# A change to a kernel

A Trainium2 kernel in raw Bass for eight cores. Each change is traced through the code before it is run; then its result is given, and at the end why.

## The inputs

From the reference program:

~~~python
kernel_name = 'mk_recurrent_d1_jaxref_r8_241f96'
_drawn_inputs = setup_inputs
def setup_inputs(seed: int=0):
    np.random.seed(seed)
    _w = jnp.asarray
    def _L0_attn_setup():
        import jax, jax.numpy as jnp
        import numpy as np
        H = 512
        D = H // 4
        key = jax.random.key(seed)
        k1, k2, k3, k4, k5 = jax.random.split(key, 5)
        x = jax.random.normal(k1, (4, 512, H), dtype=jnp.float32)
        s_in = 1.0 / np.sqrt(H)
        Wqkv = jax.random.normal(k2, (H, 3 * D), dtype=jnp.float32) * s_in
        bqkv = jax.random.normal(k3, (3 * D,), dtype=jnp.float32) * 0.01
        Wo = jax.random.normal(k4, (D, H), dtype=jnp.float32) * (1.0 / np.sqrt(D))
        bo = jax.random.normal(k5, (H,), dtype=jnp.float32) * 0.01
        return {'x': x, 'Wqkv': Wqkv, 'bqkv': bqkv, 'Wo': Wo, 'bo': bo}
    _L0_attn_in = _L0_attn_setup()
    def _L0_ffn_setup():
        import jax, jax.numpy as jnp
        import numpy as np
        H = 512
        I = 1792
        G = 128
        def dequant(q, s, g=G):
            O, In = q.shape
            return (q.reshape(O, In // g, g).astype(s.dtype) * s[:, :, None]).reshape(O, In)
        key = jax.random.key(seed)
        ks = jax.random.split(key, 7)
        x = jax.random.normal(ks[0], (2, 256, H), dtype=jnp.float32)
        def mk_qlinear(kq, ksc, out_d, in_d):
            q = jax.random.randint(kq, (out_d, in_d), -8, 8, dtype=jnp.int32)
            s = jax.random.uniform(ksc, (out_d, in_d // G), dtype=jnp.float32, minval=0.005, maxval=0.02)
            return (q, s)
        gate_q, gate_s = mk_qlinear(ks[1], ks[2], I, H)
        up_q, up_s = mk_qlinear(ks[3], ks[4], I, H)
        down_q, down_s = mk_qlinear(ks[5], ks[6], H, I)
        return {'x': x, 'gate_q': gate_q, 'gate_s': gate_s, 'up_q': up_q, 'up_s': up_s, 'down_q': down_q, 'down_s': down_s}
    _L0_ffn_in = _L0_ffn_setup()
    _d = {'L0_attn_x': _L0_attn_in['x'], 'L0_attn_Wqkv': _L0_attn_in['Wqkv'], 'L0_attn_bqkv': _L0_attn_in['bqkv'], 'L0_attn_Wo': _L0_attn_in['Wo'], 'L0_attn_bo': _L0_attn_in['bo'], 'L0_ffn_gate_q': _L0_ffn_in['gate_q'], 'L0_ffn_gate_s': _L0_ffn_in['gate_s'], 'L0_ffn_up_q': _L0_ffn_in['up_q'], 'L0_ffn_up_s': _L0_ffn_in['up_s'], 'L0_ffn_down_q': _L0_ffn_in['down_q'], 'L0_ffn_down_s': _L0_ffn_in['down_s']}
    _x0 = _d['L0_attn_x']
    _d['L0_attn_x'] = jax.random.normal(jax.random.fold_in(jax.random.key(seed), 1), (1, 2048, 512), dtype=_x0.dtype)
    del _x0
    return _d
def setup_inputs(seed=0):
    import zlib
    import numpy as np
    out = dict(_drawn_inputs(seed))
    spreads = {}
    factors = {'L0_attn_bo': 2.688}
    for name, (base, spread) in spreads.items():
        noise = np.random.default_rng([zlib.crc32(name.encode()), seed]).standard_normal(out[name].shape)
        drawn = base * np.exp(spread * noise) if base else spread * noise
        out[name] = jnp.asarray(drawn.astype(out[name].dtype))
    for name, factor in factors.items():
        out[name] = (out[name] * factor).astype(out[name].dtype)
    return out
~~~

## The kernel

This version passes the check below. Parts that the changes do not touch are left out, as marked.

~~~python
from contextlib import ExitStack
import concourse.bass as bass
from concourse import mybir
F32 = mybir.dt.float32
F16 = mybir.dt.float16
BF16 = mybir.dt.bfloat16
I32 = mybir.dt.int32
ALU = mybir.AluOpType
ACT = mybir.ActivationFunctionType
AX_X = mybir.AxisListType.X
AX_XY = mybir.AxisListType.XY
CORES = 8
P = 128
ROWS = 2048
OWN = ROWS // CORES
HID = 512
D = HID // 4
INNER = 1792
LN_EPS = 1e-5
HT = HID // P
OT = INNER // P
# ... lines 22 to 27 stand in the diff
POOL_NORMALISES = tuple(t for t in range(ROWS // P) if t not in ACT_NORMALISES)
KP = RT // 2
PAIRS = OT // 2
GATE_AT = 0
UP_AT = GATE_AT + OT * HT
DOWN_AT = UP_AT + OT * HT
BO_AT = DOWN_AT + HT * OT
# ... lines 35 to 44 left out
INVERSE_BITS = float((127 + 127) << 23)
# ... lines 46 to 48 left out
S_RING = 5
PV_LAG = 4
H_RING = 3
Y_RING = 4
G_RING = 3
F_RING = 5
WARM = 80
def ffn_items():
    def gate_up(u):
        return [(kind, 2 * u + b, g) for b in range(2) for g in range(HT) for kind in "gu"]
    def down(tile):
        return [("y", tile, j) for j in range(HT)]
    steps = []
    for u in range(PAIRS):
        gu = gate_up(u)
        if u == 0:
            steps.append(gu)
        elif u == 1:
            steps.append(gu + down(0) + down(1))
        elif u == 2:
            steps.append(gu)
        else:
            ys = down(2 * u - 4) + down(2 * u - 3)
            if u < PAIRS - 1:
                steps.append([item for n in range(HT) for item in gu[4 * n:4 * n + 4] + ys[2 * n:2 * n + 2]])
# ... lines 74 to 82 stand in the diff
POOL_Y = 8
FIRST_Y = 4
EARLY = FIRST_Y * HT
POOL_ADDS = (0, 1, 2, 4, 5)
AHEAD = EARLY + HT
MAIN = 2
# ... lines 89 to 95 stand in the diff
    return kind != "y" and tile in POOL_ADDS and at == HT - 1
def both_added(tile):
# ... lines 98 to 104 stand in the diff
        gate_up16 = sb("gate_up16", [P, 2 * HT, INNER], F16)
        gate16, up16 = gate_up16[:, 0:HT], gate_up16[:, HT:2 * HT]
        down16 = sb("down16", [P, OT, HID], F16)
        cols = sb("cols", [P, COLUMNS], F32)
        gate_col = cols[:, GATE_AT:UP_AT].rearrange("p (o g) -> p o g", g=HT)
        up_col = cols[:, UP_AT:DOWN_AT].rearrange("p (o g) -> p o g", g=HT)
        down_col = cols[:, DOWN_AT:BO_AT].rearrange("p (j t) -> p j t", t=OT)
        bo_col = cols[:, BO_AT:BQKV_AT]
        bqkv_col = cols[:, BQKV_AT:COLUMNS]
        gate_dq = sb("gate_dq", [P, OT, HT], F32)
        up_dq = sb("up_dq", [P, OT, HT], F32)
        down_dq = sb("down_dq", [P, HT, OT], F32)
        wqkv32 = sb("wqkv32", [P, HT, 3 * D], F32)
        wqkv16 = sb("wqkv16", [P, 2, HT, 3 * D], F16)
        wo32 = sb("wo32", [P, HID], F32)
        wo16 = sb("wo16", [P, 2, HID], F16)
        bqkv_sc = sb("bqkv_sc", [P, 3], F32)
        ident = sb("ident", [P, P], F32)
        ones16 = sb("ones16", [P, P], F16)
        shift_up = sb("shift_up", [P, P], BF16)
        absmax = sb("absmax", [P, 5], F32)
        absmax_all = sb("absmax_all", [P, 4], F32)
        ones_rows = sb("ones_rows", [4, P], F32)
# ... lines 128 to 136 stand in the diff
        attn_unscale = sb("attn_unscale", [P, 1], F32)
        act_warm = sb("act_warm", [P, 1], F32)
        xnT = sb("xnT", [P, 2, HT, ROWS], F16)
        bn6 = sb("bn6", [P, RT, 6], F32)
# ... lines 141 to 146 left out
        attnT = sb("attnT", [P, HT, OWN], F32)
        ysum = sb("ysum", [P, HT, OWN], F32)
        x_res = sb("x_res", [P, HT, OWN], F32)
        q32 = sb("q32", [P, OWN], F32)
        k32 = sb("k32", [P, 2, BANK], F32)
        q16 = sb("q16", [P, 2, OWN], F16)
        k16 = sb("k16", [P, 2, ROWS], F16)
        v16 = sb("v16", [P, 2, RT, D + 1], F16)
# ... lines 155 to 157 left out
        neg_max = sb("neg_max", [P, OWN], F16)
        p16 = sb("p16", [P, P_RING, 2, 2, OWN], F16)
        inv_sum = sb("inv_sum", [P, QT], F32)
        o_norm = sb("o_norm", [P, QT, D], F32)
        o16 = sb("o16", [P, 2, OWN], F16)
        with ExitStack() as rows_scope:
            x_rows = sb("x_rows", [P, RT, HID], F32, rows_scope)
        g32 = sb("g32", [P, G_RING, 2, OWN], F32)
        u32 = sb("u32", [P, G_RING, 2, OWN], F32)
        silu32 = sb("silu32", [P, 2, OWN], F32)
        h32 = sb("h32", [P, 2, 2, OWN], F32)
        h16 = sb("h16", [P, H_RING, 2, 2, OWN], F16)
        y_part = sb("y_part", [P, Y_RING, HT, OWN], F32)
        bank = [ctx.enter_context(nc.psum_tensor(f"bank{b}", [P, BANK], F32)) for b in range(8)]
# ... lines 172 to 174 left out
        ffn_ps, silu_ps = (bank[3], bank[4], bank[0], bank[1], bank[2]), bank[5]
        names = """weights_landed wo_landed scales_landed residual_landed gate_up_landed gate_up_rest_landed
            down_landed out_stored ident_zeroed ident_ready ones_ready v_ones_ready consts_ready absmax_ready absmax_turned row_max_ready row_diag_ready absmax_spread wo_absmax_ready wo_absmax_turned wo_max_ready wo_absmax_spread fit_ready wo_fit_ready w_scaled w_hi_ready wk_ready wqv_ready
            wo_hi_ready wo_ready qkv_scales_ready scales_ready stats_ready moments_ready var_ready mul_ready half_ready
            rstd_ready xn_ready xn_act_ready xn_transposed xn_hi_ready xn_lo_ready q_product
            k_product v_product q32_ready k32_ready q_hi_ready q_lo_ready
# ... lines 181 to 187 stand in the diff
        x_landed = [ctx.enter_context(nc.semaphore(f"x_landed_{c}")) for c in range(NG)]
        def drained(item):
            if drained_by_vector(item):
                return s["dve_drained"], DVE_ITEMS.index(item) + 1
            return s["act_drained"], ACT_ITEMS.index(item) + 1
        def produced(item):
            return s["ffn_product"], FFN_ITEMS.index(item) // 2 + 1
        def ffn_out(item):
            pair, half = divmod(FFN_ITEMS.index(item), 2)
            held = ffn_ps[(pair - AHEAD) % F_RING]
# ... lines 198 to 203 stand in the diff
            return ysum[:, j, :] if j in POOL_LAST else bank[6 + j % 2][:, 0:OWN]
        def scores_of(kp):
            return score_ps[kp % S_RING].rearrange("p (k q) -> p k q", q=OWN)
        def xT_at(t):
            return (0, 1, 7)[t % 3] if t < GROUPS[3][0] else t % 2
        def xT_ps(t):
            return bank[xT_at(t)].rearrange("p (i r) -> p i r", r=P)
        def early(pair):
            return FFN_ITEMS[2 * pair:2 * pair + 2]
        def tiles_of(c):
            return range(*GROUPS[c])
        def rows_of(c):
            return slice(GROUPS[c][0] * P, GROUPS[c][1] * P)
# ... lines 217 to 220 left out
        outv = outT.rearrange("(j p) r -> p j r", p=P)
        block = ctx.enter_context(nc.Block())
        @block.sync
        def _(sp):
            xv = x.rearrange("(t p) h -> p t h", p=P)
            for c in range(NG):
# ... lines 227 to 232 stand in the diff
                sp.dma_start(outv[:, j, :], x_res[:, j, :]).then_inc(s["out_stored"], 16)
            sp.wait_ge(s["out_stored"], 16 * HT)
        @block.gpsimd
        def _(pool):
# ... lines 237 to 247 left out
            nc.gpsimd.memset(ysum[:], 0.0).then_inc(s["ysum_zeroed"], 1)
            def normalise(t):
                pool.wait_ge(s["rstd_ready"], group_of(t) + 1)
                nc.gpsimd.tensor_scalar(x_rows[:, t, :], x_rows[:, t, :], x_mul[:, t:t + 1],
                                        x_add[:, t:t + 1], ALU.mult, ALU.add
                                        ).then_inc(s["xn_ready"], 1)
            def scale_w(m):
                part = slice(m * D, (m + 1) * D)
                pool.wait_ge(s["fit_ready"], 1)
                nc.gpsimd.tensor_scalar(wqkv32[:, :, part], wqkv32[:, :, part], fit[:, 0:1], 0.0,
                                        ALU.mult, ALU.add).then_inc(s["w_scaled"], 1)
            def w_lo(m, n):
                part = slice(m * D, (m + 1) * D)
                pool.wait_ge(s["w_scaled"], n - 1)
                pool.wait_ge(s["w_hi_ready"], n)
                nc.gpsimd.tensor_tensor(wqkv16[:, 1, :, part], wqkv32[:, :, part],
                                        wqkv16[:, 0, :, part], ALU.subtract).then_inc(s["wqv_ready"], 1)
            def split_q():
                pool.wait_ge(s["q32_ready"], 1)
                pool.wait_ge(s["q_hi_ready"], 1)
                nc.gpsimd.tensor_tensor(q16[:, 1, :], q32[:], q16[:, 0, :], ALU.subtract
                                        ).then_inc(s["q_lo_ready"], 1)
            def split_k(c):
                pool.wait_ge(s["k32_ready"], c + 1)
                pool.wait_ge(s["k_hi_ready"], c + 1)
                nc.gpsimd.tensor_tensor(k16[:, 1, rows_of(c)], k32[:, c % 2, 0:width(c)],
                                        k16[:, 0, rows_of(c)], ALU.subtract
                                        ).then_inc(s["k_lo_ready"], 1)
            def normalise_group(c):
                tiles = slice(*GROUPS[c])
# ... lines 278 to 283 left out
                nc.gpsimd.tensor_tensor(x_add[:, tiles], minus_mean[:, tiles], x_mul[:, tiles], ALU.mult
# ... lines 285 to 290 left out
            first, rest = slice(0, FIRST_Y * P), slice(FIRST_Y * P, INNER)
            def add_y(tile):
                js = [j for j in range(HT) if not drained_by_vector(("y", tile, j))]
                pool.wait_ge(*drained(("y", tile, js[-1])))
                if tile == 0:
                    pool.wait_ge(s["ysum_zeroed"], 1)
                else:
                    pool.wait_ge(s["y_added"], tile)
                nc.gpsimd.tensor_tensor(ysum[:, js[0]:], ysum[:, js[0]:],
                                        y_part[:, tile % Y_RING, js[0]:], ALU.add
                                        ).then_inc(s["y_added"], 1)
            def h_lo(u):
                pool.wait_ge(s["h_hi_ready"], u + 1)
                nc.gpsimd.tensor_tensor(h16[:, u % H_RING, 1], h32[:, u % 2], h16[:, u % H_RING, 0],
                                        ALU.subtract).then_inc(s["h_lo_ready"], 1)
            def add_gate_up(tile):
                for n, (kind, dst) in enumerate((("g", g32), ("u", u32))):
                    pool.wait_ge(*drained((kind, tile, HT - 1)))
                    pool.wait_ge(*drained((kind, tile, HT - 2)))
                    nc.gpsimd.tensor_tensor(dst[:, tile // 2 % G_RING, tile % 2, :],
# ... lines 311 to 316 stand in the diff
            load_weights(gate_up16[:, :, rest], gate_up_q[:, :, rest], "gate_up_rest_landed")
            scale_w(0)
            scale_w(2)
# ... lines 320 to 322 left out
            load_weights(down16[:], down_q, "down_landed")
            split_k(0)
            split_q()
            normalise_group(3)
# ... lines 327 to 332 stand in the diff
            add_gate_up(1)
            add_gate_up(2)
# ... lines 335 to 340 stand in the diff
                if u == MAIN:
                    add_gate_up(FIRST_Y)
                if u < PAIRS:
# ... lines 344 to 350 left out
            for n, j in enumerate(POOL_LAST):
                pool.wait_ge(s["final_silu"], j + 1)
                pool.wait_ge(s["attn_stored"], j + 1)
                nc.gpsimd.tensor_tensor(ysum[:, j, :], ysum[:, j, :], attnT[:, j, :], ALU.mult
                                        ).then_inc(s["final_pool_scaled"], 1)
                pool.wait_ge(s["final_pool_scaled"], n + 1)
                nc.gpsimd.tensor_tensor(x_res[:, j, :], ysum[:, j, :], x_res[:, j, :], ALU.add
                                        ).then_inc(s["final_pool_ready"], 1)
        @block.scalar
        def _(act):
            act.dma_start(wqkv32[:], wqkv.rearrange("(i p) f -> p i f", p=P)
                          ).then_inc(s["weights_landed"], 16)
            act.dma_start(cols[:], columns).then_inc(s["scales_landed"], 16)
            def xn_hi(t):
                act.wait_ge(s["xn_transposed"], t + 1)
                nc.scalar.activation(xnT[:, 0, :, t * P:(t + 1) * P],
                                     xT_ps(t), ACT.Copy
                                     ).then_inc(s["xn_hi_ready"], 1)
            def w_hi(m):
                part = slice(m * D, (m + 1) * D)
                if m == 1:
                    nc.scalar.activation(wqkv16[:, 0, :, part], wqkv32[:, :, part], ACT.Copy,
                                         scale=fit[:, 0:1]).then_inc(s["w_hi_ready"], 1)
                else:
                    act.wait_ge(s["w_scaled"], 1 if m == 0 else 2)
                    nc.scalar.activation(wqkv16[:, 0, :, part], wqkv32[:, :, part], ACT.Copy
# ... lines 377 to 405 left out
            def drain(item):
                kind, tile, at = item
                act.wait_ge(*produced(item))
                if kind == "y":
                    if tile >= Y_RING:
                        act.wait_ge(s["y_added"], tile - Y_RING + 1)
# ... lines 412 to 414 left out
                elif added_by_pool(item):
                    if tile >= Y_RING:
                        act.wait_ge(s["y_added"], tile - Y_RING + 1)
# ... lines 418 to 420 left out
                else:
                    if tile // 2 >= G_RING:
                        act.wait_ge(s["h_ready"], tile // 2 - G_RING + 1)
                    dst = (g32 if kind == "g" else u32)[:, tile // 2 % G_RING, tile % 2, :]
                    scale = (gate_dq if kind == "g" else up_dq)[:, tile, at:at + 1]
                nc.scalar.activation(dst, ffn_out(item), ACT.Copy, scale=scale
                                     ).then_inc(s["act_drained"], 1)
            def silu(u):
# ... lines 429 to 432 left out
                else:
                    act.wait_ge(*drained(("g", 2 * u + 1, HT - 1)))
                if u:
                    act.wait_ge(s["h_ready"], u)
                if u == 1:
                    act.wait_ge(*drained(early(AHEAD - 2)[1]))
                nc.scalar.activation(silu_of(u), g32[:, u % G_RING], ACT.Silu).then_inc(s["silu_done"], 1)
            def h_hi(u):
                act.wait_ge(s["h_ready"], u + 1)
                if u >= H_RING:
                    act.wait_ge(*produced(("y", 2 * (u - H_RING) + 1, HT - 1)))
# ... lines 444 to 491 left out
            for kp in range(KP):
# ... lines 493 to 501 left out
                if kp == 5:
                    act.wait_ge(s["wo_fit_ready"], 1)
                    nc.scalar.activation(wo16[:, 0, :], wo32[:], ACT.Copy, scale=fit[:, 3:4]
                                         ).then_inc(s["wo_hi_ready"], 1)
            drain_early(AHEAD - 2)
            drain_early(AHEAD - 1)
            def o_hi():
                act.wait_ge(s["o_transposed"], 1)
                nc.scalar.activation(o16[:, 0, :], tail_ps[:, 0:OWN], ACT.Identity,
                                     bias=bqkv_sc[:, 2:3]).then_inc(s["o_hi_ready"], 1)
            def store_attention(j):
                act.wait_ge(s["attn_product"], j + 1)
                src = (tail_ps, o_ps)[j // 2][:, (j % 2) * OWN:(j % 2 + 1) * OWN]
                nc.scalar.activation(attnT[:, j, :], src, ACT.Identity, scale=attn_unscale[:, 0:1],
                                     bias=bo_col[:, j:j + 1]).then_inc(s["attn_stored"], 1)
            u_last = PAIRS - 1
# ... lines 518 to 525 stand in the diff
                act.wait_ge(s["h_ready"], u_last + b + 1)
                act.wait_ge(*produced(("y", 2 * (u_last - H_RING) + 1, HT - 1)))
                nc.scalar.activation(h16[:, u_last % H_RING, 0, b], silu_of(u_last)[:, b], ACT.Copy
                                     ).then_inc(s["h_hi_ready"], 1)
            for u in range(MAIN, len(FFN_STEPS)):
                for n, item in enumerate(i for i in FFN_STEPS[u] if not drained_by_vector(i)):
                    if n == 2 and u < PAIRS:
                        silu(u - 1)
                    if n == 6 and u < PAIRS:
                        h_hi(u - 1)
                    if n == 8 and u == u_last:
                        last_silu(0)
                    if n == 2 and u == u_last + 1:
                        last_h_hi(1)
                    drain(item)
                if u == MAIN:
# ... lines 542 to 555 stand in the diff
            for n, j in enumerate(POOL_LAST):
                act.wait_ge(s["final_pool_ready"], n + 1)
                act.dma_start(outv[:, j, :], x_res[:, j, :]).then_inc(s["out_stored"], 16)
        @block.vector
        def _(dve):
            small = [0]
            def chain(op):
                small[0] += 1
                op.then_inc(s["dve_small"], 1)
                dve.wait_ge(s["dve_small"], small[0])
            def row_statistics(c, first=0, last=4):
                if first == 0:
                    dve.wait_ge(x_landed[c], 16)
                for t in tiles_of(c)[first:last]:
# ... lines 570 to 572 left out
            def moments(c):
                dve.wait_ge(s["stats_ready"], c + 1)
                for t in tiles_of(c):
                    last = nc.vector.bn_aggr(mean_var[:, t, :], bn6[:, t, :])
                last.then_inc(s["moments_ready"], 1)
                if c == 3:
                    split_v(0)
                tiles = slice(*GROUPS[c])
                dve.wait_ge(s["moments_ready"], c + 1)
                nc.vector.tensor_scalar(var_eps[:, tiles], mean_var[:, tiles, 1], X_SCALE ** -2,
                                        LN_EPS * X_SCALE ** -2, ALU.mult, ALU.add)
                nc.vector.tensor_scalar(minus_mean[:, tiles], mean_var[:, tiles, 0], -1.0, None, ALU.mult
# ... lines 585 to 588 left out
            def xn_lo(c, first=0, last=4):
                for t in tiles_of(c)[first:last]:
                    dve.wait_ge(s["xn_hi_ready"], t + 1)
                    nc.vector.tensor_tensor(xnT[:, 1, :, t * P:(t + 1) * P],
                                            xT_ps(t),
                                            xnT[:, 0, :, t * P:(t + 1) * P], ALU.subtract
                                            ).then_inc(s["xn_lo_ready"], 1)
            def split_v(c):
                dve.wait_ge(s["v_hi_ready"], c + 1)
                t0, t1 = GROUPS[c]
                nc.vector.scalar_tensor_tensor(v16[:, 1, t0:t1, 0:D],
                                               v_ps[:, 0:width(c)].rearrange("p (t d) -> p t d", d=D),
                                               qkv_unscale[:, 0:1], v16[:, 0, t0:t1, 0:D],
                                               ALU.mult, ALU.subtract).then_inc(s["v_lo_ready"], 1)
            def wk_lo():
                part = slice(D, 2 * D)
# ... lines 605 to 608 left out
            def reduce_scores(c):
                for qt in range(QT):
                    item = c * QT + qt
                    dve.wait_ge(s["max_product"], item + 1)
                    nc.vector.reduce_max(max_parts[:, qt, c:c + 1], max_ps[item % 2][:, 0:width(c)], AX_X
                                         ).then_inc(s["max_reduced"], 1)
            def accumulate(item):
                kind, tile, at = item
                dve.wait_ge(*produced(item))
                if kind == "y":
                    scale = down_dq[:, at, tile:tile + 1]
                    dst = ysum[:, at, :]
                    if drained_by_vector(("y", tile - 1, at)):
                        dve.wait_ge(*drained(("y", tile - 1, at)))
                    else:
                        dve.wait_ge(s["y_added"], tile)
                else:
                    dve.wait_ge(*drained((kind, tile, at - 1)))
                    dst = (g32 if kind == "g" else u32)[:, tile // 2 % G_RING, tile % 2, :]
                    scale = (gate_dq if kind == "g" else up_dq)[:, tile, at:at + 1]
                nc.vector.scalar_tensor_tensor(dst, ffn_out(item), scale, dst, ALU.mult, ALU.add
                                               ).then_inc(s["dve_drained"], 1)
            def make_h(u):
# ... lines 632 to 636 left out
                else:
                    dve.wait_ge(*drained(("u", 2 * u + 1, HT - 1)))
                if u >= 2:
                    dve.wait_ge(s["h_lo_ready"], u - 1)
                nc.vector.tensor_tensor(h32[:, u % 2], silu_of(u), u32[:, u % G_RING], ALU.mult
# ... lines 642 to 644 left out
                    accumulate(item)
            def powers_of_two(of):
                chain(nc.vector.tensor_scalar(bound[:, of], bound[:, of], 2.0 ** -20, None, ALU.max))
                chain(nc.vector.tensor_scalar(fit[:, of].bitcast(I32), bound[:, of].bitcast(I32),
# ... lines 649 to 654 stand in the diff
            dve.wait_ge(s["scales_landed"], 16)
            nc.vector.reduce_max(absmax[:, 1:2], bqkv_col, AX_X, apply_absolute_value=True)
            nc.vector.reduce_max(absmax[:, 2:3], gate_col, AX_XY, apply_absolute_value=True)
            nc.vector.reduce_max(absmax[:, 3:4], up_col, AX_XY, apply_absolute_value=True
# ... lines 659 to 661 left out
            nc.vector.reduce_max(row_max[:], turned_ps[0:4, :], AX_X).then_inc(s["row_max_ready"], 1)
            dve.wait_ge(s["row_max_ready"], 1)
            nc.vector.tensor_scalar(row_diag[:], ident[0:4, 0:4], row_max[:, 0:1], None, ALU.mult
# ... lines 665 to 668 left out
            chain(nc.vector.tensor_copy(absmax_all[:], spread_ps))
            nc.vector.tensor_scalar(bound[:, 2:3], absmax_all[:, 2:3], absmax_all[:, 3:4],
                                    FFN_L1 * FFN_L1, ALU.mult, ALU.mult)
            nc.vector.tensor_copy(bound[:, 0:1], absmax_all[:, 0:1])
            chain(nc.vector.scalar_tensor_tensor(bound[:, 1:2], absmax_all[:, 0:1], QKV_L1,
                                                 absmax_all[:, 1:2], ALU.mult, ALU.add))
            powers_of_two(slice(0, 3)).then_inc(s["fit_ready"], 1)
# ... lines 676 to 678 left out
            chain(nc.vector.tensor_scalar(unfit[:, 0:3].bitcast(I32), fit[:, 0:3].bitcast(I32), -1.0,
                                          INVERSE_BITS, ALU.mult, ALU.add))
            nc.vector.tensor_scalar(qkv_unscale[:], unfit[:, 0:1], fit[:, 1:2], 1.0 / X_SCALE,
                                    ALU.mult, ALU.mult)
            nc.vector.tensor_scalar(bqkv_sc[:], bqkv_col, fit[:, 1:2], None, ALU.mult
# ... lines 684 to 692 left out
            nc.vector.tensor_scalar(exp_scale[:], unfit[:, 1:2], unfit[:, 1:2], float(D) ** -0.5,
                                    ALU.mult, ALU.mult)
            nc.vector.tensor_scalar(shift_less[:], fit[:, 1:2], fit[:, 1:2],
                                    PROB_EXP * LN2 * float(D) ** 0.5, ALU.mult, ALU.mult)
            nc.vector.tensor_scalar(gate_dq[:], gate_col, 1.0 / X_SCALE, None, ALU.mult)
            nc.vector.tensor_scalar(up_dq[:], up_col, fit[:, 2:3], 1.0 / X_SCALE, ALU.mult, ALU.mult)
            nc.vector.tensor_scalar(down_dq[:], down_col, unfit[:, 2:3], None, ALU.mult
# ... lines 700 to 702 left out
            accumulate_early(1)
            split_v(2)
            accumulate_early(2)
            reduce_scores(2)
# ... lines 707 to 712 stand in the diff
            nc.vector.reduce_max(absmax[:, 4:5], wo32[:], AX_X, apply_absolute_value=True
                                 ).then_inc(s["wo_absmax_ready"], 1)
            reduce_scores(4)
            dve.wait_ge(s["scales_ready"], 1)
            dve.wait_ge(s["max_reduced"], NG * QT)
            nc.vector.reduce_max(max_col[:], max_parts[:], AX_X).then_inc(s["max_done"], 1)
            dve.wait_ge(s["max_done"], 1)
            nc.vector.tensor_scalar(max_less[:], max_col[:], shift_less[:, 0:1], -(2.0 ** -SHIFT_EXP),
                                    ALU.subtract, ALU.mult).then_inc(s["max_moved"], 1)
            dve.wait_ge(s["max_moved"], 1)
            for qt in range(QT):
                last = nc.vector.tensor_scalar(neg_max[:, qt * P:(qt + 1) * P], ident[:],
                                               max_less[:, qt:qt + 1], None, ALU.mult)
            last.then_inc(s["shift_ready"], 1)
            def fit_wo():
                dve.wait_ge(s["wo_absmax_spread"], 1)
                chain(nc.vector.tensor_copy(bound[:, 3:4], spread_ps[:, 0:1]))
                powers_of_two(slice(3, 4)).then_inc(s["wo_fit_ready"], 1)
                dve.wait_ge(s["wo_fit_ready"], 1)
                chain(nc.vector.tensor_scalar(unfit[:, 3:4].bitcast(I32), fit[:, 3:4].bitcast(I32), -1.0,
                                              INVERSE_BITS, ALU.mult, ALU.add))
                nc.vector.tensor_tensor(attn_unscale[:], unfit[:, 3:4], unfit[:, 1:2], ALU.mult)
            def wo_lo():
                dve.wait_ge(s["wo_hi_ready"], 1)
                nc.vector.scalar_tensor_tensor(wo16[:, 1, :], wo32[:], fit[:, 3:4], wo16[:, 0, :],
                                               ALU.mult, ALU.subtract).then_inc(s["wo_ready"], 1)
# ... lines 739 to 742 left out
            for kp in range(KP):
# ... lines 744 to 749 left out
                nc.vector.tensor_tensor(p16[:, kp % P_RING, 1], scores_of(kp),
                                        p16[:, kp % P_RING, 0], ALU.subtract
                                        ).then_inc(s["p_lo_ready"], 1)
                if kp == 0:
                    dve.wait_ge(s["wo_absmax_turned"], 1)
                    nc.vector.reduce_max(wo_max[:], turned_ps[0:1, :], AX_X).then_inc(s["wo_max_ready"], 1)
# ... lines 756 to 759 left out
            def normalise_o():
# ... lines 761 to 764 left out
                for qt in range(QT):
                    last = nc.vector.tensor_scalar(o_norm[:, qt, :], sums[:, qt, 0:D],
                                                   inv_sum[:, qt:qt + 1], None, ALU.mult)
                last.then_inc(s["o_scaled"], 1)
            def split_o():
                dve.wait_ge(s["o_hi_ready"], 1)
                nc.vector.scalar_tensor_tensor(o16[:, 1, :], tail_ps[:, 0:OWN], bqkv_sc[:, 2:3],
                                               o16[:, 0, :], ALU.add, ALU.subtract
                                               ).then_inc(s["o_lo_ready"], 1)
            u_last = PAIRS - 1
            def make_last_h(b):
                dve.wait_ge(s["silu_done"], u_last + b + 1)
                dve.wait_ge(*drained(("u", 2 * u_last + b, HT - 1)))
                nc.vector.tensor_tensor(silu_of(u_last)[:, b], silu_of(u_last)[:, b], u32[:, u_last % G_RING, b],
                                        ALU.mult).then_inc(s["h_ready"], 1)
            def last_h_lo(b):
                dve.wait_ge(s["h_hi_ready"], u_last + b + 1)
                nc.vector.tensor_tensor(h16[:, u_last % H_RING, 1, b], silu_of(u_last)[:, b],
                                        h16[:, u_last % H_RING, 0, b], ALU.subtract
                                        ).then_inc(s["last_h_lo_ready"], 1)
            for u in range(MAIN, len(FFN_STEPS)):
                for n, item in enumerate(i for i in FFN_STEPS[u] if drained_by_vector(i)):
                    if u == MAIN and n == 5:
                        normalise_o()
                    if n == (4 if u == MAIN else 3) and u < PAIRS:
                        make_h(u - 1)
                    if u == MAIN + 1 and n == 0:
                        split_o()
                    if u == u_last and n == 9:
# ... lines 794 to 804 stand in the diff
                nc.vector.tensor_tensor(last_silu_at(j), last_silu_at(j), attnT[:, j, :], ALU.mult
                                        ).then_inc(s["final_scaled"], 1)
                dve.wait_ge(s["residual_landed"], 16)
                dve.wait_ge(s["final_scaled"], n + 1)
                nc.vector.tensor_tensor(x_res[:, j, :], last_silu_at(j), x_res[:, j, :], ALU.add
                                        ).then_inc(s["final_ready"], 1)
        @block.tensor
        def _(pe):
            def transpose_xn(t):
# ... lines 814 to 820 left out
                for i in range(HT):
                    last = nc.tensor.transpose(bank[xT_at(t)][:, i * P:(i + 1) * P],
                                               x_rows[:, t, i * P:(i + 1) * P], ident[:])
                last.then_inc(s["xn_transposed"], 1)
# ... lines 825 to 844 left out
            def project(out, w0, rows):
                for i in range(HT):
                    for w, a in SPLITS:
                        last = nc.tensor.matmul(out, wqkv16[:, w, i, w0:w0 + D], xnT[:, a, i, rows],
# ... lines 849 to 851 left out
            def project_q():
                pe.wait_ge(s["wqv_ready"], 1)
                project(q_ps[:, 0:OWN], 0, slice(0, OWN)).then_inc(s["q_product"], 1)
# ... lines 855 to 861 left out
            def project_v(c, tiles):
# ... lines 863 to 867 left out
                for t in tiles:
                    n = t - GROUPS[c][0]
                    for i in range(HT):
                        for a, w in SPLITS:
                            last = nc.tensor.matmul(v_ps[:, n * D:(n + 1) * D],
# ... lines 873 to 876 left out
                if tiles[-1] == GROUPS[c][1] - 1:
                    last.then_inc(s["v_product"], 1)
# ... lines 879 to 890 left out
            def wait_for_pair(pair):
                for item in FFN_ITEMS[2 * pair:2 * pair + 2]:
                    pe.wait_ge(*drained(item))
            def ffn_product(item):
                kind, tile, at = item
                n = FFN_ITEMS.index(item)
                pair = n // 2
                if n % 2 == 0:
# ... lines 899 to 908 left out
                    elif pair < AHEAD:
                        wait_for_pair(pair - 2)
                    elif pair < AHEAD + F_RING:
                        if pair == AHEAD:
                            pe.wait_ge(s["gate_up_rest_landed"], 16)
                        pe.wait_ge(s["p_lo_ready"], KP - S_RING + 1 + pair - AHEAD)
# ... lines 915 to 924 stand in the diff
                    if kind == "y":
                        w = down16[:, tile, at * P:(at + 1) * P]
                        moving = h16[:, tile // 2 % H_RING, part, tile % 2, :]
                    else:
                        w = (gate16 if kind == "g" else up16)[:, at, tile * P:(tile + 1) * P]
                        moving = xnT[:, part, at, 0:OWN]
# ... lines 931 to 936 stand in the diff
            pe.wait_ge(s["ones_ready"], 2)
            keep_busy(WARM)
            pe.wait_ge(s["ident_ready"], 1)
# ... lines 940 to 999 left out
            def subtract_maximum(kp):
# ... lines 1001 to 1003 left out
                for b in range(2):
                    last = nc.tensor.matmul(score_ps[kp % S_RING][:, b * OWN:(b + 1) * OWN], shift_up[:],
                                            neg_max[:], start=False, stop=(b == 1))
                last.then_inc(s["score_product"], 1)
            def weighted_values(kp):
# ... lines 1009 to 1013 left out
                for b in range(2):
                    for qt in range(QT):
                        for n, (w, a) in enumerate(SPLITS):
                            last = nc.tensor.matmul(o_ps[:, qt * (D + 1):(qt + 1) * (D + 1)],
# ... lines 1018 to 1022 left out
                last.then_inc(s["pv_product"], 1)
            def transpose_o():
                pe.wait_ge(s["o_scaled"], 1)
                wait_for_pair(AHEAD - 1)
                for qt in range(QT):
                    last = nc.tensor.transpose(tail_ps[:, qt * P:(qt + 1) * P], o_norm[:, qt, :], ident[:])
                last.then_inc(s["o_transposed"], 1)
            def attention_out():
                pe.wait_ge(s["wo_ready"], 1)
                pe.wait_ge(s["o_lo_ready"], 1)
                for j in range(HT):
                    out = (tail_ps, o_ps)[j // 2][:, (j % 2) * OWN:(j % 2 + 1) * OWN]
                    for n, (a, b) in enumerate(SPLITS):
                        last = nc.tensor.matmul(out, wo16[:, a, j * P:(j + 1) * P], o16[:, b, :],
                                                start=(n == 0), stop=(n == 2))
                    last.then_inc(s["attn_product"], 1)
# ... lines 1039 to 1055 left out
            made = 2 * AHEAD
            for kp in range(KP - PV_LAG, KP):
                weighted_values(kp)
                if kp < KP - 2:
                    early_product(AHEAD - 2 + kp - (KP - PV_LAG))
                if KP - PV_LAG < kp < KP - 1:
                    ffn_product(FFN_ITEMS[made])
                    ffn_product(FFN_ITEMS[made + 1])
                    made += 2
            for n, item in enumerate(FFN_ITEMS):
                if n >= made:
                    ffn_product(item)
                if n == 2 * AHEAD + 17:
# ... lines 1069 to 1074 stand in the diff
    import concourse.bacc as bacc
    from concourse.bass_utils import run_bass_kernel_spmd
    def columns(a, width):
        a = np.asarray(a).reshape(-1, P, width)
        return a.transpose(1, 0, 2)
    def grouped(q):
        q = np.asarray(q)
        return q.T.reshape(-1, P, q.shape[0]).transpose(1, 0, 2)
    x = np.asarray(L0_attn_x)[0]
    per_output = np.concatenate([columns(a, width).reshape(P, -1) for a, width in (
        (L0_ffn_gate_s, HT), (L0_ffn_up_s, HT), (L0_ffn_down_s, OT), (L0_attn_bo, 1),
# ... lines 1086 to 1091 stand in the diff
    shared = {name: np.ascontiguousarray(a) for name, a in shared.items()}
    maps = []
    for core in range(CORES):
        r0 = core * OWN
        own_first = np.concatenate([x[r0:], x[:r0]])
        maps.append({"x": np.ascontiguousarray(own_first),
                     "xT": np.ascontiguousarray(x[r0:r0 + OWN].T), **shared})
# ... lines 1099 to 1101 left out
    out = nc.dram_tensor("outT", (HID, OWN), F32, kind="ExternalOutput").ap()
    build(nc, *args, out)
    result = run_bass_kernel_spmd(nc, maps, core_ids=list(range(CORES)))
    rows = [np.asarray(result.results[core]["outT"]).T for core in range(CORES)]
    return np.concatenate(rows)[None]
~~~

## The check

Each version is built for the chip and then run in the instruction-level simulator with its race detector on. The run must end, and the outputs must be finite and agree with the reference within bounds. A version can fail by a data race, a semaphore race, a deadlock, NaN or inf, wrong values, a read of memory that it has not written, or a refusal by the build. The simulator fills memory that was never written with NaN and refuses most reads of bytes that still belong to an earlier tile.

## Change 1, to the kernel above

~~~diff
--- before.py
+++ after.py
@@ -22,6 +22,8 @@
 RT = ROWS // P
 QT = OWN // P
 BANK = 512
+WHOLE = 2
+WHOLE_FROM = OT - WHOLE
 GROUPS = ((0, 2), (2, 4), (4, 8), (8, 12), (12, 16))
 NG = len(GROUPS)
 ACT_NORMALISES = (1, 3, 6, 10, 14)
@@ -74,9 +76,6 @@
             else:
                 steps.append(gu[:4] + ys[:2] + gu[4:8] + ys[2:4] + gu[8:] + ys[4:])
     steps.append(down(OT - 4) + down(OT - 3))
-    last = down(OT - 2) + down(OT - 1)
-    last.sort(key=lambda item: item[2] // 2)
-    steps.append(last)
     return steps
 FFN_STEPS = ffn_items()
 FFN_ITEMS = [item for step in FFN_STEPS for item in step]
@@ -89,7 +88,7 @@
 def drained_by_vector(item):
     kind, tile, at = item
     if kind == "y":
-        return tile >= OT - 2 or (tile > POOL_Y and at < 2)
+        return tile > POOL_Y and at < 2
     return 0 < at < (HT - 1 if tile in POOL_ADDS else HT)
 def added_by_pool(item):
     kind, tile, at = item
@@ -98,7 +97,7 @@
     return 2 * POOL_ADDS.index(tile) + 2
 DVE_ITEMS = [i for i in FFN_ITEMS if drained_by_vector(i)]
 ACT_ITEMS = [i for i in FFN_ITEMS if not drained_by_vector(i)]
-def build(nc, x, xT, wqkv, wo, columns, gate_up_q, down_q, outT):
+def build(nc, x, xT, wqkv, wo, columns, down_rows, gate_up_q, down_q, outT):
     with ExitStack() as ctx:
         def sb(name, shape, dt, scope=ctx):
             return scope.enter_context(nc.sbuf_tensor(name, shape, dt))
@@ -128,9 +127,13 @@
         row_max = sb("row_max", [4, 1], F32)
         row_diag = sb("row_diag", [4, 4], F32)
         wo_max = sb("wo_max", [1, 1], F32)
-        bound = sb("bound", [P, 4], F32)
-        fit = sb("fit", [P, 4], F32)
-        unfit = sb("unfit", [P, 4], F32)
+        bound = sb("bound", [P, 5], F32)
+        fit = sb("fit", [P, 5], F32)
+        unfit = sb("unfit", [P, 5], F32)
+        down_max = sb("down_max", [P, 1], F32)
+        y_unscale = sb("y_unscale", [P, 1], F32)
+        down32 = sb("down32", [P, WHOLE, HID], F32)
+        down_lo = sb("down_lo", [P, WHOLE, HID], F16)
         qkv_unscale = sb("qkv_unscale", [P, 1], F32)
         exp_scale = sb("exp_scale", [P, 1], F32)
         shift_less = sb("shift_less", [P, 1], F32)
@@ -181,7 +184,7 @@
             k_hi_ready k_lo_ready v_hi_ready v_lo_ready max_product max_reduced max_done max_moved
             shift_ready score_product exp_done p_hi_ready p_lo_ready pv_product
             sum_inverted o_scaled o_transposed o_hi_ready o_lo_ready
-            attn_product attn_stored last_h_lo_ready dve_small ysum_zeroed ffn_product dve_drained act_drained
+            attn_product attn_stored last_h_lo_ready down_rows_landed down_fit_ready down_fitted down_scaled down_hi_made down_lo_made y_done y_joined dve_small ysum_zeroed ffn_product dve_drained act_drained
             gu_added silu_done h_ready h_hi_ready h_lo_ready y_added final_silu final_scaled
             final_ready final_pool_scaled final_pool_ready""".split()
         s = {n: ctx.enter_context(nc.semaphore(n)) for n in names}
@@ -198,6 +201,10 @@
             if pair < AHEAD:
                 held = (bank[7], bank[6])[pair % 2] if pair < EARLY - 1 else (bank[5], bank[7])[pair % 2]
             return held[:, half * OWN:(half + 1) * OWN]
+        def whole_pair(j):
+            return len(FFN_ITEMS) // 2 + j // 2
+        def whole_out(j):
+            return ffn_ps[(whole_pair(j) - AHEAD) % F_RING][:, (j % 2) * OWN:(j % 2 + 1) * OWN]
         def silu_of(u):
             return silu_ps.rearrange("p (b r) -> p b r", r=OWN) if u else silu32[:]
         def last_silu_at(j):
@@ -227,6 +234,8 @@
                 t0, t1 = GROUPS[c]
                 sp.dma_start(x_rows[:, t0:t1, :], xv[:, t0:t1, :]).then_inc(x_landed[c], 16)
             sp.dma_start(wo32[:], wo).then_inc(s["wo_landed"], 16)
+            sp.dma_start(down32[:].rearrange("p t h -> p (t h)"), down_rows.partition_broadcast(P)
+                         ).then_inc(s["down_rows_landed"], 16)
             sp.dma_start(x_res[:], xT.rearrange("(j p) r -> p j r", p=P)).then_inc(s["residual_landed"], 16)
             for n, j in enumerate(DVE_LAST):
                 sp.wait_ge(s["final_ready"], n + 1)
@@ -311,6 +320,22 @@
                                             dst[:, tile // 2 % G_RING, tile % 2, :],
                                             y_part[:, tile % Y_RING, n, :], ALU.add
                                             ).then_inc(s["gu_added"], 1)
+            def fit_down_rows():
+                pool.wait_ge(s["down_rows_landed"], 16)
+                pool.wait_ge(s["down_fit_ready"], 1)
+                nc.gpsimd.tensor_scalar(down32[:], down32[:], fit[:, 4:5], 0.0, ALU.mult, ALU.add
+                                        ).then_inc(s["down_fitted"], 1)
+            def make_whole_down():
+                whole = down16[:, WHOLE_FROM:]
+                pool.wait_ge(s["down_landed"], 16)
+                pool.wait_ge(s["down_fitted"], 1)
+                nc.gpsimd.tensor_tensor(down32[:], whole, down32[:], ALU.mult
+                                        ).then_inc(s["down_scaled"], 1)
+                pool.wait_ge(s["down_scaled"], 1)
+                nc.gpsimd.tensor_copy(whole, down32[:]).then_inc(s["down_hi_made"], 1)
+                pool.wait_ge(s["down_hi_made"], 1)
+                nc.gpsimd.tensor_tensor(down_lo[:], down32[:], whole, ALU.subtract
+                                        ).then_inc(s["down_lo_made"], 1)
             normalise_group(0)
             load_weights(gate_up16[:, :, first], gate_up_q[:, :, first], "gate_up_landed")
             normalise_group(1)
@@ -327,6 +352,7 @@
             split_k(1)
             normalise_group(4)
             split_k(2)
+            fit_down_rows()
             split_k(3)
             add_gate_up(0)
             split_k(4)
@@ -335,6 +361,7 @@
             for kp in range(KP):
                 if kp == 2:
                     h_lo(0)
+                    make_whole_down()
             add_y(0)
             add_y(1)
             for u in range(MAIN, len(FFN_STEPS)):
@@ -518,8 +545,6 @@
             def last_silu(b):
                 act.wait_ge(*drained(("g", 2 * u_last + b, HT - 1)))
                 act.wait_ge(s["h_ready"], u_last)
-                if b:
-                    act.wait_ge(s["last_h_lo_ready"], b)
                 nc.scalar.activation(silu_of(u_last)[:, b], g32[:, u_last % G_RING, b], ACT.Silu
                                      ).then_inc(s["silu_done"], 1)
             def last_h_hi(b):
@@ -542,14 +567,14 @@
                     o_hi()
                 if u == u_last:
                     last_h_hi(0)
+                    last_silu(1)
                     store_attention(0)
-                    last_silu(1)
                 if u == u_last + 1:
                     for j in range(1, HT - 1):
                         store_attention(j)
             store_attention(HT - 1)
             for j in range(HT):
-                act.wait_ge(*drained(("y", OT - 1, j)))
+                act.wait_ge(s["y_joined"], j + 1)
                 if j == DVE_LAST[0]:
                     act.wait_ge(s["attn_stored"], HT)
                 nc.scalar.activation(last_silu_at(j), ysum[:, j, :], ACT.Silu).then_inc(s["final_silu"], 1)
@@ -649,6 +674,23 @@
                                               0x7F800000, None, ALU.bitwise_and))
                 return nc.vector.tensor_scalar(fit[:, of].bitcast(I32), fit[:, of].bitcast(I32), -1.0,
                                                SCALE_BITS, ALU.mult, ALU.add)
+            def fit_down():
+                dve.wait_ge(s["down_rows_landed"], 16)
+                chain(nc.vector.reduce_max(down_max[:], down32[:], AX_XY, apply_absolute_value=True))
+                chain(nc.vector.tensor_scalar(bound[:, 4:5], down_max[:], 8.0, None, ALU.mult))
+                powers_of_two(slice(4, 5)).then_inc(s["down_fit_ready"], 1)
+                dve.wait_ge(s["down_fit_ready"], 1)
+                chain(nc.vector.tensor_scalar(unfit[:, 4:5].bitcast(I32), fit[:, 4:5].bitcast(I32), -1.0,
+                                              INVERSE_BITS, ALU.mult, ALU.add))
+                chain(nc.vector.tensor_tensor(y_unscale[:], unfit[:, 4:5], unfit[:, 2:3], ALU.mult))
+            def join_y(j):
+                if j < 2:
+                    dve.wait_ge(*drained(("y", WHOLE_FROM - 1, j)))
+                else:
+                    dve.wait_ge(s["y_added"], WHOLE_FROM)
+                dve.wait_ge(s["y_done"], j // 2 + 1)
+                nc.vector.scalar_tensor_tensor(ysum[:, j, :], whole_out(j), y_unscale[:, 0:1], ysum[:, j, :],
+                                               ALU.mult, ALU.add).then_inc(s["y_joined"], 1)
             statistics(0)
             dve.wait_ge(s["weights_landed"], 16)
             nc.vector.reduce_max(absmax[:, 0:1], wqkv32[:], AX_XY, apply_absolute_value=True)
@@ -707,6 +749,7 @@
             xn_lo(4)
             accumulate_early(5)
             split_v(3)
+            fit_down()
             accumulate_early(6)
             reduce_scores(3)
             dve.wait_ge(s["wo_landed"], 16)
@@ -794,11 +837,13 @@
                         make_last_h(0)
                     if u == u_last and n == 12:
                         last_h_lo(0)
-                    if u == u_last + 1 and n == 2:
+                    if u == u_last + 1 and n == 1:
                         last_h_lo(1)
                     accumulate(item)
                 if u == u_last:
                     make_last_h(1)
+            for j in range(HT):
+                join_y(j)
             for n, j in enumerate(DVE_LAST):
                 dve.wait_ge(s["final_silu"], j + 1)
                 dve.wait_ge(s["attn_stored"], j + 1)
@@ -915,10 +960,7 @@
                     else:
                         wait_for_pair(pair - F_RING)
                 if kind == "y":
-                    if tile // 2 == PAIRS - 1:
-                        pe.wait_ge(s["last_h_lo_ready"], tile % 2 + 1)
-                    else:
-                        pe.wait_ge(s["h_lo_ready"], tile // 2 + 1)
+                    pe.wait_ge(s["h_lo_ready"], tile // 2 + 1)
                     if tile == 0 and at == 0:
                         pe.wait_ge(s["down_landed"], 16)
                 for part in range(2):
@@ -931,6 +973,21 @@
                     last = nc.tensor.matmul(ffn_out(item), w, moving, start=(part == 0), stop=(part == 1))
                 if n % 2:
                     last.then_inc(s["ffn_product"], 1)
+            def whole_down(tile, j):
+                n = tile - WHOLE_FROM
+                if n == 0 and j % 2 == 0:
+                    wait_for_pair(whole_pair(j) - F_RING)
+                if j == 0:
+                    pe.wait_ge(s["last_h_lo_ready"], n + 1)
+                    pe.wait_ge(s["down_lo_made"], 1)
+                out = slice(j * P, (j + 1) * P)
+                hi, lo = down16[:, tile, out], down_lo[:, n, out]
+                for part, (w, a) in enumerate(((hi, 0), (lo, 0), (hi, 1))):
+                    last = nc.tensor.matmul(whole_out(j), w, h16[:, tile // 2 % H_RING, a, n, :],
+                                            start=(n == 0 and j % 2 == 0 and part == 0),
+                                            stop=(n == WHOLE - 1 and j % 2 == 1 and part == 2))
+                if n == WHOLE - 1 and j % 2 == 1:
+                    last.then_inc(s["y_done"], 1)
             def early_product(pair):
                 for item in early(pair):
                     ffn_product(item)
@@ -1069,6 +1126,9 @@
                     transpose_o()
                 if n == 2 * AHEAD + 27:
                     attention_out()
+            for tile in range(WHOLE_FROM, OT):
+                for j in range(HT):
+                    whole_down(tile, j)
 def kernel(L0_attn_x, L0_attn_Wqkv, L0_attn_bqkv, L0_attn_Wo, L0_attn_bo, L0_ffn_gate_q,
            L0_ffn_gate_s, L0_ffn_up_q, L0_ffn_up_s, L0_ffn_down_q, L0_ffn_down_s):
     import numpy as np
@@ -1086,6 +1146,7 @@
         (L0_attn_bqkv, 1))], axis=1)
     shared = {
         "wqkv": np.asarray(L0_attn_Wqkv), "wo": np.asarray(L0_attn_Wo), "columns": per_output,
+        "down_rows": np.asarray(L0_ffn_down_s).T[WHOLE_FROM:].reshape(-1),
         "gate_up_q": np.concatenate([grouped(L0_ffn_gate_q), grouped(L0_ffn_up_q)], axis=1),
         "down_q": grouped(L0_ffn_down_q),
     }
~~~

### Trace

1. The diff, hunk by hunk.
 - Constants: WHOLE = 2, WHOLE_FROM = 12.
 - `ffn_items` loses the y items of tiles 12 and 13. FFN_STEPS has 8 entries (0..7).
 - `drained_by_vector` for y becomes `tile > 8 and at < 2`.
 - `build` gains `down_rows`. New SBUF: down_max, y_unscale, down32 (4096 B per partition), down_lo (2048 B); bound, fit and unfit widen to 5 columns.
 - Eight new semaphores; `whole_pair`, `whole_out` over the ffn_ps banks.
 - SP: a broadcast DMA into down32. Pool: `fit_down_rows`, `make_whole_down`.
 - ACT: `last_silu` loses its `last_h_lo_ready` wait and moves ahead of `store_attention(0)`; the final silu waits on y_joined.
 - DVE: `fit_down`, `join_y`, `last_h_lo(1)` at n == 1.
 - PE: `last_h_lo_ready` moves from `ffn_product` to `whole_down`. Host: the down_rows array.

2. Item counts. Gate and up give 14 * 8 = 112 items, y gives 12 * 4 = 48, total 160, so 80 pairs. EARLY = 16, AHEAD = 20. `whole_pair(0)` = 80, bank index (80 - 20) % 5 = 0, bank 3; `whole_pair(2)` = 81, bank 4. `wait_for_pair(75)` and `wait_for_pair(76)` wait for the last readers of those banks. Closed.

3. Accumulation flags in `whole_down`. For tile 12, j = 0, part 0 has start, which clears bank 3's bits. j = 1 has no start, finds clear bits and overwrites, then adds. j = 2 starts bank 4, and tile 13 only adds. The Trainium skill's PSUM page allows one start per bank when the later group uses disjoint columns, which is the case here. y_done reaches 1 after tile 13, j = 1, and 2 after j = 3; `join_y` waits for `j // 2 + 1`. DVE reading bank 3 while PE writes bank 4 uses two banks. Closed.

4. Values of the new weights. The host gives down_s.T[12:], 2 x 512 values, in the [tile, output] order of down32. Pool multiplies by fit[4]; then q * scale goes to hi in down16 and the remainder to down_lo. Products are hi*hi, lo*hi, hi*lo. h carries fit[2] through up_dq, and y_unscale = unfit[4] * unfit[2]. The bound is 8 * max, matching q in -8..7. Consistent.

5. Does anyone read down16[:, 12:] as integers after Pool overwrites it? The remaining y items stop at tile 11. Pool waits down_landed before the rewrite, and PE waits down_lo_made, last in a chain with down_scaled and down_hi_made. `fit_down_rows` rewrites down32 after down_fit_ready, which follows the chained reduce. Closed. All these Pool operands are in SBUF.

6. Could `fit_down_rows` before `split_k(3)` deadlock? DVE reaches `fit_down` after `xn_lo(4)` and `split_v(3)`. `normalise_group(4)` and `split_k(2)` are already issued on Pool. PE's order of project and score products in that part is left out, so only the absence of a printed cycle can be stated.

7. ysum. `join_y(0)` and `join_y(1)` wait for y11's DVE drain. `join_y(2)` and `join_y(3)` wait for y_added ≥ 12. Pool's `add_y` lines in the MAIN loop are left out; the passing code's vector accumulate of (y, 12, 2) also needed y_added ≥ 12. ACT's final silu waits y_joined j + 1, after the ysum write. No printed fault.

8. Step 7 item positions. DVE's items are y10.0, y10.1, y11.0, y11.1, so n == 1 exists and `last_h_lo(1)` is issued once. ACT's items are y10.2, y10.3, y11.2, y11.3, so n == 2 exists for `last_h_hi(1)`. DVE waits there for h_hi_ready ≥ 8 while ACT needs products y10.2 and y10.3, which wait only for older drains five pairs back. No cycle in the printed lines.

9. The removed wait in `last_silu`. silu_of(6) is silu_ps = bank[5], with `b` choosing a half of that same bank. Step 6's vector items: tile 12 gives n = 0..5 (at 1, 2, 3 for g and u), tile 13 gives n = 6..11, with (g, 13, 3) at n = 10, and y9.0, y9.1 are n = 12, 13. DVE issues `make_last_h(0)` before n = 9 and `last_h_lo(0)` before item 12.

10. ACT at the end of step 6 now runs `last_h_hi(0)`, then `last_silu(1)` directly. `last_h_hi(0)` reads bank 5 half 0 and increments h_hi_ready to 7. `last_h_lo(0)` on DVE waits exactly `h_hi_ready, u_last + b + 1` = 7, then reads `silu_of(u_last)[:, 0]` from bank 5.

11. Is `last_silu(1)` ordered after that read by anything else? Its waits are `drained(("g", 13, 3))`, reached at n = 10, before `last_h_lo(0)` is issued, and `h_ready ≥ 6`, met before `make_last_h(0)`. Neither follows `last_h_lo(0)`. In the other direction, `last_h_lo(0)` waits h_hi_ready = 7 and not silu_done = 8. So the ACT write of bank 5 half 1 and the DVE read of bank 5 half 0 are unordered. One increment releases DVE just as ACT moves to the write, so overlap is the likely schedule too.

12. Do disjoint halves save it? Columns 0..255 and 256..511 share no bytes, but the Trainium skill's PSUM page says that ScalarE and VectorE on one bank and quadrant at once collide even at disjoint columns. Both span 128 partitions, so all four quadrants coincide. The removed `act.wait_ge(s["last_h_lo_ready"], b)` was the line that ordered these two.

13. The other bank 5 accesses. `make_last_h(1)` waits silu_done ≥ 8, `last_h_hi(1)` waits h_ready ≥ 8, and `last_h_lo(1)` waits h_hi_ready ≥ 8, so the second half stays serial. The remaining FFN pairs are each drained by one engine: y9..y11 (0,1) by DVE and (2,3) by ACT. Only the pair of step 11 is open.

14. Weighing. The new weight path, flags and joins hold up in the printed lines; a hidden cycle around `fit_down_rows` and the SBUF total stay unproven. The unordered ACT write and DVE read of bank 5 exist on every schedule. The forecast is a PSUM bank conflict between `last_silu(1)` and `last_h_lo(0)`, reported as a data race.

Verdict before the run: it fails with a data race (chance of passing: 10 in 100).

### Result

The version failed with a data race.

~~~text
PsumBankConflict: PSUM bank conflict (core 0): DVE READ(bank5) and the earlier Activation WRITE(bank5) both use PSUM bank 5, partitions 0-31, and nothing orders them: the earlier instruction is Activation instruction #153 and engine DVE is only synchronized with Activation instructions through #152.
Prior Instruction I-628 : ACT Activation wait:S[h_ready]>=6 out=[dt.float32@bank5_set+256:[[512, 128], [1, 256]]] in=[dt.float32@g32_set+256:[[1536, 128], [1, 256]], 0, 1, 0] func=ActivationFunctionType.Silu  update:S[silu_done]++1
Current Instruction I-1143 : DVE TensorTensor wait:S[h_hi_ready]>=7 out=[dt.float16@h16_set+512:[[3072, 128], [1, 256]]] in=[dt.float32@bank5_set:[[512, 128], [1, 256]], dt.float16@h16_set:[[3072, 128], [1, 256]]] op=AluOpType.subtract  update:S[last_h_lo_ready]++1
~~~

## Trying a fix

Steps 10 to 12 found this fault: Activation instruction #153 is `last_silu(1)`, writing bank5 from offset 256, and the DVE subtract is `last_h_lo(0)`, waiting only for `h_hi_ready` at 7. A repair can restore the `last_h_lo_ready` wait ahead of that write.

~~~diff
--- before.py
+++ after.py
@@ -546,4 +546,6 @@
                 act.wait_ge(*drained(("g", 2 * u_last + b, HT - 1)))
                 act.wait_ge(s["h_ready"], u_last)
+                if b:
+                    act.wait_ge(s["last_h_lo_ready"], b)
                 nc.scalar.activation(silu_of(u_last)[:, b], g32[:, u_last % G_RING, b], ACT.Silu
                                      ).then_inc(s["silu_done"], 1)
~~~

`last_h_lo(0)` raises `last_h_lo_ready` to 1 after its read, so the write of `last_silu(1)` now follows it. No cycle appears: that read needs only `h_hi_ready` at 7, which the preceding `last_h_hi(0)` gives. `last_silu(1)` stays ahead of `store_attention(0)`, and no buffer or count is added. The remaining risk is a later fault in `whole_down` or `join_y` that the stop at bank5 hid; the printed flags, waits and scales make it modest. Chance of passing: 88 in 100.

The patched version passed the check.

The pass confirms the cause: with the deleted wait back the check is clean, though the patched version was not run on a chip. It is a cure and adds only the order that the shared bank needs. It gives up one deletion of the change, and with it the overlap of `last_silu(1)` with `last_h_lo(0)`; the move ahead of `store_attention(0)` stays. A repair need not be that line in that place: the same wait at the call of `last_silu(1)` would order the pair too. The count of `h_hi_ready` is only the read's own wait: DVE must also first pass its items of tile 13, whose products PE makes before y9.2 and y9.3, which ACT has already drained by then, so there is still no cycle.

## Why change 1 failed

The Trainium skill's PSUM page gives the rule that decides the case: ScalarE and VectorE may not be in one bank and quadrant unordered, even at disjoint columns. Before the change, `if b:` / `act.wait_ge(s["last_h_lo_ready"], b)` held the write behind the read.

The PSUM page gives the chip outcome for an overlap: `PSUM_COLLISION` and mostly wrong data for the reader; a write that collides only with a read, as here, was measured to land intact. On a chip: not run.

The trace in hindsight. The forecast of the trace was right. Steps 10 to 12 decided it.

Step 8 is false where it says that products y10.2 and y10.3 "wait only for older drains five pairs back". They also wait `pe.wait_ge(s["h_lo_ready"], tile // 2 + 1)`, which is 6 for tile 10.

Step 11's "overlap is the likely schedule too" was a guess; the message shows only missing order.

Steps 6 and 7 rested on left-out lines. The patched version keeps `fit_down_rows`, `join_y` and the new SBUF tensors and passes, which settles for the simulator the doubts about a deadlock, about y_added and about space.

To carry over. When a wait between two engines is deleted or an instruction is moved across it, list every access of the same PSUM bank and quadrant by the other engine, disjoint columns included, and find the remaining wait that orders each pair.
